# A change to a kernel

A Trainium2 kernel in raw Bass. Each change is traced through the code before it is run; then its result is given, and at the end why.

## The inputs

The reference program's inputs, by name, type and shape:

~~~text
x: float32 [50000, 128]
src: int32 [25000]
dst: int32 [25000]
L0_gnn_W1: float32 [128, 256]
L0_gnn_b1: float32 [256]
L0_gnn_W2: float32 [256, 128]
L0_gnn_b2: float32 [128]
L1_gnn_W_msg: float32 [128, 128]
L1_gnn_b_msg: float32 [128]
L1_gnn_W_att: float32 [256, 1]
L1_gnn_b_att: float32 [1]
L1_gnn_W_ih: float32 [384, 128]
L1_gnn_b_ih: float32 [384]
L1_gnn_W_hh: float32 [384, 128]
L1_gnn_b_hh: float32 [384]
L1_gnn_gamma: float32 [128]
L1_gnn_beta: float32 [128]
~~~

## The kernel

This version passes the check below. Parts that the changes do not touch are left out, as marked.

~~~python
from contextlib import ExitStack
import concourse.bass as bass
import numpy as np
from concourse import mybir
N = 50000
E = 25000
D = 128
P = 128
J = 4
GN = J * P
NG = -(-N // GN)
NP = NG * GN
NT = NG * J
TAIL = N - (NG - 1) * GN
U = 4
KEPT = 54
FREE = NG - KEPT
# ... lines 18 to 31 left out
AD_CHUNKS = [min(P, NT - at) for at in range(0, NT, P)]
# ... lines 33 to 47 left out
        self.cols = cols
# ... lines 49 to 56 left out
class Group:
    def __init__(self, i, c, kept=None, unroll=U):
        self.i, self.c, self.unroll = i, c, unroll
        self.index = i * unroll + c
        self.fixed = isinstance(i, int)
        self.kept = self.index >= FREE if self.fixed else kept
    def slot(self, k):
        return self.c % k
    def done(self):
        return self.i * self.unroll + (self.c + 1)
    def freed(self, k):
        return self.i * self.unroll + (self.c + 1 - k)
    def pairs(self):
        return self.i * (self.unroll // 2) + (self.c + 1) // 2
    def dma(self, k, n=1):
        return self.i * (16 * n * (self.unroll // k)) + 16 * n * (self.c // k + 1)
    def dma_freed(self, k, n=1):
        return self.i * (16 * n * (self.unroll // k)) + 16 * n * (self.c // k)
def groups_of_slot(u, k):
    return len(range(u, NG, k))
def wait_all_dmas(eng, slots, n=1, groups=NG):
    for u, sem in enumerate(slots):
        eng.wait_ge(sem, 16 * n * len(range(u, groups, len(slots))))
def wait(eng, sem, value):
    if isinstance(value, int) and value <= 0:
        return
    eng.wait_ge(sem, value)
def in_register(eng, value):
    return value if isinstance(value, int) else eng.to_reg(value)
def run_pass(eng, step, lag, kept_only=False, unroll=U):
    def at(i, u, kept=None):
        def group_of(stage_lag):
            g = Group(i, u - stage_lag, kept, unroll)
            return None if g.fixed and not (FREE if kept_only else 0) <= g.index < NG else g
        return group_of
    first, border, last = -(-(lag + unroll) // unroll), FREE // unroll, NG // unroll
    if not kept_only:
        for t in range(first * unroll):
            step(at(t // unroll, t % unroll))
        with eng.Fori(first, border) as i:
            for u in range(unroll):
                step(at(i, u, False))
    for t in range(border * unroll, (border + first) * unroll):
        step(at(t // unroll, t % unroll))
    with eng.Fori(border + first, last) as i:
        for u in range(unroll):
# ... lines 103 to 109 stand in the diff
            return ctx.enter_context(nc.sbuf_tensor(name, shape, dt))
        def sem(name):
            return ctx.enter_context(nc.semaphore(name))
        def sems(name, k):
            return [sem(f"{name}{u}") for u in range(k)]
        XP = nc.dram_tensor("XP", [NG, P, J * D], F32).ap()
        G2 = nc.dram_tensor("G2", [NG, P, J * D], F32).ap()
        MT = nc.dram_tensor("MT", [NG, P, J * DM], F32).ap()
        SUM = nc.dram_tensor("SUM", [NG, P, J * D], F32).ap()
        SUMM = nc.dram_tensor("SUMM", [NG, P, J * DM], F32).ap()
        OWN = nc.dram_tensor("OWN", [NG, P, J * D], F32).ap()
        YT = nc.dram_tensor("YT", [NG, P, GN], F32).ap()
# ... lines 122 to 135 stand in the diff
        ones = sb("ones", [P, P])
        after = sb("after", [P, P])
        iota_b = sb("iota_b", [P, BACK + WIDE])
        part_n = sb("part_n", [P, 1])
# ... lines 140 to 155 left out
        DINV = sb("DINV", [P, NT])
        DSQ = sb("DSQ", [P, NT])
# ... lines 158 to 200 left out
        def kept(g, at=0, n=GN):
            return keep[:, bass.ds((g.index - FREE) * GN + at, n)]
        spare = [tile[:].rearrange("p j d -> p (j d)") for tile in gath]
# ... lines 204 to 249 left out
        win_eq = after_steps[:, 0:(W + 1) * P].rearrange("p (w e) -> p w e", w=W + 1)
        first_steps.close()
        pages = several("page", 28, [P, J * DM])[::-1]
        def names(*counts):
# ... lines 254 to 260 stand in the diff
        c_y, c_ad, c_h, c_hn, c_a, c_r, c_z, c_t, (c_sq,) = names(4, 4, 4, 4, 2, 2, 2, 2, 1)
        c_sg = pages[25:27]
        o_h, o_y, o_t, o_o = names(4, 4, 4, 4)
        loaded = sem("loaded")
        w_loaded = sem("w_loaded")
        consts = sem("consts")
        oh_ready = sem("oh_ready")
        oh_used = sem("oh_used")
        steps_ready = sem("steps_ready")
        deg_plus = sem("deg_plus")
        rooted = sem("rooted")
        coarse = sem("coarse")
        c_rows = sem("c_rows")
        starts_sb = sem("starts_sb")
        windows = sem("windows")
        windows_f = sem("windows_f")
        windows_T = sem("windows_T")
        held_steps = sem("held_steps")
        run_steps = sem("run_steps")
        fold_steps = sem("fold_steps")
        dinv_ready = sem("dinv_ready")
        ready = sem("ready")
        dchain = sem("dchain")
        block = ctx.enter_context(nc.Block())
        gen = {k: sem("q_" + k) for k in "tables clear idx colT rows rows2 msg same prod att attd new out place total".split()}
        x_in, s_st = sems("x_in", 4), sems("s_st", 4)
# ... lines 287 to 294 stand in the diff
        h_st, ad_st = sems("h_st", 4), sem("ad_st")
        c_iny, c_ina, h_in = sems("c_iny", 4), sems("c_ina", 4), sems("h_in", 4)
        c_sgs, c_oh, c_agg, c_aT, c_pr, c_pz, c_pi, c_rs, c_zs, c_t1, c_t2, c_ns, c_ds, c_zd, c_hh, c_sqs = (
            sem("c_" + k) for k in "sg oh agg aT pr pz pi rs zs t1 t2 ns d zd hh sqs".split())
        bn_v, bn_r, bn_ok = sem("bn_v"), sem("bn_r"), sem("bn_ok")
        o_iny, o_st = sems("o_iny", 4), sems("o_st", 4)
        o_q, o_tr, o_s6, o_sd, o_dq, o_var, o_root, o_rs, o_oo = (sem("o_" + k) for k in "q tr s6 sd dq var root rs oo".split())
        W_LOADS = 15
        CONSTS = 15
        ROUND = 16 * FREE // 4
        def general_clear(sp, n, table, width, stored):
            flag = sp.value_load(slow_i[0:1, 0:1], min_val=0, max_val=1)
            with sp.If(flag > 0):
                stored()
                with sp.Fori(0, NG) as g:
                    sp.dma_start(table[bass.ds(g, 1)].rearrange("a p n -> (a p) n"), zeros[:, 0:J * width])\
                      .then_inc(gen["clear"], 16)
            stored()
        def general_pool(pool, n, rows, sums, width):
            q = gen
            flag = pool.value_load(slow_i[0:1, 0:1], min_val=0, max_val=1)
            with pool.If(flag > 0):
                pool.wait_ge(q["clear"], 16 * NG * (n + 1))
                last_row = pool.to_reg(NP - 1)
                with pool.Fori(0, ET) as t:
# ... lines 320 to 322 left out
                    pool.indirect_dma_start(e_msg[:, 0:width], None, rows, bass.IndirectOffsetOnAxis(ap=one_src[:, 0:1], axis=0),
                                            bounds_check=last_row, oob_is_err=False).then_inc(q["rows"], 16)
                    pool.indirect_dma_start(e_sum[:, 0:width], None, sums, bass.IndirectOffsetOnAxis(ap=one_tab[:, 0:1], axis=0),
                                            bounds_check=last_row, oob_is_err=False).then_inc(q["rows2"], 16)
                    if n == 2:
                        pool.indirect_dma_start(e_tgt[:, 0:width], None, rows, bass.IndirectOffsetOnAxis(ap=one_tab[:, 0:1], axis=0),
# ... lines 329 to 331 left out
                    pool.indirect_dma_start(sums, bass.IndirectOffsetOnAxis(ap=one_out[:, 0:1], axis=0), e_new[:, 0:width], None,
# ... lines 333 to 341 left out
        def general_tensor(pe, n, width):
            flag = pe.value_load(slow_i[0:1, 0:1], min_val=0, max_val=1)
            q = gen
            with pe.If(flag > 0):
                with pe.Fori(0, ET) as t:
                    pe.wait_ge(q["idx"], t + (n * ET + 1))
                    nc.tensor.transpose(bank[5][:, 0:P], e_col[:], ident[:]).then_inc(q["colT"], 1)
                    pe.wait_ge(q["same"], t + (n * ET + 1))
                    nc.tensor.matmul(bank[6][:, 0:width], e_same[:], e_msg[:, 0:width], start=True, stop=True).then_inc(q["prod"], 1)
        def general_vector(dve, n, width, link):
            flag = dve.value_load(slow_i[0:1, 0:1], min_val=0, max_val=1)
            q = gen
            with dve.If(flag > 0):
                with dve.Fori(0, ET) as t:
# ... lines 356 to 358 left out
                    nc.vector.tensor_scalar(e_col[:], ones[:], e_dstf[:, bass.ds(t, 1)], None, ALU.mult).then_inc(q["idx"], 1)
# ... lines 360 to 368 left out
                    dve.wait_ge(q["rows"], t * 16 + (16 * n * ET + 16))
# ... lines 370 to 388 left out
        def _(sp):
            sp.dma_start(dst_e[:], dst[0:EP].rearrange("(p k) -> p k", p=P)).then_inc(loaded, 16)
            sp.dma_start(src_e[:], src[0:EP].rearrange("(p k) -> p k", p=P)).then_inc(loaded, 16)
            for t, a in ((w1_sb, w1), (wih_sb, wih), (whh_sb, whh), (b1_sb, b1), (bih_sb, bih), (bhh_sb, bhh)):
                sp.dma_start(t[:], a).then_inc(w_loaded, 16)
            sp.dma_start(w2_sb[:], w2.rearrange("(k p) o -> p k o", k=2)).then_inc(w_loaded, 16)
            sp.dma_start(wm_sb[:], wmsg).then_inc(w_loaded, 16)
            sp.dma_start(watt_sb[:, 0:1], watt[0:D]).then_inc(w_loaded, 16)
            sp.dma_start(watt_sb[:, 1:2], watt[D:2 * D]).then_inc(w_loaded, 16)
            sp.dma_start(gb_sb[:, 0:1], gamma).then_inc(w_loaded, 16)
            sp.dma_start(gb_sb[:, 1:2], beta).then_inc(w_loaded, 16)
            sp.dma_start(batt_sb[:, 0:1], batt.partition_broadcast(P)).then_inc(w_loaded, 16)
            sp.dma_start(b2_row[:], b2.partition_broadcast(P)).then_inc(w_loaded, 16)
            sp.dma_start(bm_row[:], bmsg.partition_broadcast(P)).then_inc(w_loaded, 16)
            with sp.Fori(0, KEPT) as i:
                sp.dma_start(keep[:, bass.ds(i * GN, GN)], x[bass.ds(i + FREE, 1)].rearrange("a p n -> (a p) n")).then_inc(kept_in, 16)
            def scale(group_of):
                if (g := group_of(0)) and not g.kept:
                    k = g.slot(4)
                    wait(sp, s_done, g.freed(4))
                    sp.dma_start(s_x[k], group_of_table(x, g)).then_inc(x_in[k], 16)
                if g := group_of(3):
# ... lines 411 to 413 left out
                    if g.kept:
                        wait(sp, s_half, half)
                    sp.dma_start(group_of_table(XP, g), s_o[k]).then_inc(s_st[k], 16)
# ... lines 417 to 427 stand in the diff
                    wait(sp, a_gs, g.done())
                    sp.dma_start(group_of_table(G2, g), a_g[k]).then_inc(a_st[k], 16)
                    wait(sp, a_rs, g.done())
                    sp.dma_start(group_of_table(OWN, g), a_r[k]).then_inc(a_st[k], 16)
            run_pass(sp, conv, 6)
            general_clear(sp, 1, SUM, D, lambda: wait_all_dmas(sp, a_st, 2))
            def norm(group_of):
                if g := group_of(0):
                    k = g.slot(4)
                    wait(sp, n_zz, g.freed(4))
                    if g.fixed and g.index < 4:
                        wait(sp, n_agg, g.index)
                    sp.dma_start(n_r[k], group_of_table(OWN, g)).then_inc(n_in[k], 16)
                if g := group_of(6):
                    k = g.slot(4)
                    wait(sp, n_trc, g.done())
                    sp.dma_start(group_of_table(YT, g), n_T[k]).then_inc(n_yst[k], 16)
                if g := group_of(8):
                    k = g.slot(8)
                    wait(sp, n_mc, g.done())
                    sp.dma_start(group_of_table(MT, g), n_m[k][:]).then_inc(n_mst[k], 16)
                    if not g.kept:
                        wait(sp, n_hk, g.done())
                        sp.dma_start(group_of_table(HN, g), n_h[g.slot(4)]).then_inc(h_st[g.slot(4)], 16)
            run_pass(sp, norm, 8, unroll=8)
            sp.wait_ge(n_ad, 1)
            for q, rows in enumerate(AD_CHUNKS):
                sp.dma_start(ad_rows[q * P:q * P + rows, :], n_r[0][0:rows, q * P:(q + 1) * P]).then_inc(ad_st, 16)
            def stored():
                wait_all_dmas(sp, n_yst)
                wait_all_dmas(sp, n_mst)
                sp.wait_ge(ad_st, 16 * len(AD_CHUNKS))
                wait_all_dmas(sp, h_st, 1, FREE)
            general_clear(sp, 2, SUMM, DM, stored)
            def gru(group_of):
# ... lines 463 to 469 stand in the diff
                    wait(sp, c_ds, g.freed(4))
                    wait(sp, c_pz, g.freed(4))
                    sp.dma_start(c_y[k], group_of_table(YT, g)).then_inc(c_iny[k], 16)
                    if not g.kept:
                        wait(sp, c_t1, g.freed(4))
                        sp.dma_start(c_hn[k], group_of_table(HN, g)).then_inc(h_in[k], 16)
                if (g := group_of(7)) and not g.kept:
                    k = g.slot(4)
                    wait(sp, c_hh, g.done())
                    sp.dma_start(group_of_table(HT, g), c_h[k]).then_inc(h_st[k], 16)
            run_pass(sp, gru, 7)
            wait_all_dmas(sp, h_st, 2, FREE)
            sp.wait_ge(c_sqs, NG)
            def final(group_of):
                if g := group_of(0):
                    k = g.slot(4)
                    wait(sp, o_tr, g.freed(4))
                    if not g.kept:
                        wait(sp, o_q, g.freed(4))
                        sp.dma_start(o_h[k], group_of_table(HT, g)).then_inc(h_in[k], 16)
                    sp.dma_start(o_y[k], group_of_table(YT, g)).then_inc(o_iny[k], 16)
                if g := group_of(9):
                    k = g.slot(4)
                    wait(sp, o_oo, g.done())
                    sp.dma_start(group_of_table(out, g), o_o[k]).then_inc(o_st[k], 16)
            run_pass(sp, final, 9, unroll=8)
            wait_all_dmas(sp, o_st)
        @block.gpsimd
        def _(pool):
# ... lines 499 to 501 left out
            nc.gpsimd.iota(bound_c[:, 0:1], [[0, 1]], base=FAST_COLS[0][0], channel_multiplier=GN, **exact).then_inc(consts, 1)
            nc.gpsimd.iota(bound_c[:, 1:2], [[0, 1]], base=FAST_COLS[1][0], channel_multiplier=GN, **exact).then_inc(consts, 1)
            nc.gpsimd.iota(bound_c[:, 2:3], [[0, 1]], base=FAST_COLS[2][0], channel_multiplier=GN, **exact).then_inc(consts, 1)
            nc.gpsimd.iota(bound_r[:, 0, :], [[GN, NG]], base=FAST_COLS[0][0], channel_multiplier=0, **exact).then_inc(consts, 1)
            nc.gpsimd.iota(bound_r[:, 1, :], [[GN, NG]], base=FAST_COLS[1][0], channel_multiplier=0, **exact).then_inc(consts, 1)
            nc.gpsimd.iota(bound_r[:, 2, :], [[GN, NG]], base=FAST_COLS[2][0], channel_multiplier=0, **exact).then_inc(consts, 1)
# ... lines 508 to 520 left out
            for w in range(W):
                nc.gpsimd.indirect_dma_start(c_row[0:NG, w, :], None, dst[0:EP].rearrange("(a b) -> a b", b=ET),
                                             bass.IndirectOffsetOnAxis(ap=coarse_i[0:NG, w:w + 1], axis=0)).then_inc(c_rows, 16)
            pool.wait_ge(starts_sb, 1)
            for arr, win in ((src, win_src), (dst, win_dst)):
                flat = arr.rearrange("(a b) -> a b", b=1)
                for w in range(W):
                    nc.gpsimd.indirect_dma_start(win[0:NG, w, :], None, flat,
                                                 bass.IndirectOffsetOnAxis(ap=start_i[0:NG, w:w + 1], axis=0)).then_inc(windows, 16)
            def gathers(n, rows, sums, sums_by_row, width, used_rows, stored):
                flag = pool.value_load(slow_i[0:1, 0:1], min_val=0, max_val=1)
                with pool.If(flag < 1):
                    last_row = pool.to_reg(NP - 1)
                    stored()
                    for index in range(NG):
                        g = Group(index // U, index % U)
                        k = g.slot(4)
                        wait(pool, used_rows, g.freed(4))
                        for w in range(W):
                            at = w * NG + index
                            nc.gpsimd.indirect_dma_start(gath[k][:, w, 0:width], None, rows,
                                                         bass.IndirectOffsetOnAxis(ap=ROWI[:, at:at + 1], axis=0),
# ... lines 543 to 547 left out
                general_pool(pool, n, rows, sums_by_row, width)
                with pool.If(flag > 0):
                    for index in range(NG):
                        g = Group(index // U, index % U)
                        k = g.slot(4)
                        wait(pool, used_rows, g.freed(4))
                        nc.gpsimd.dma_start(gath[k][:, :, 0:width],
                                            sums[index].rearrange("p (j d) -> p j d", d=width)).then_inc(landed[k], 16)
# ... lines 556 to 559 left out
            def conv_rows_stored():
                wait_all_dmas(pool, a_st, 2)
                pool.wait_ge(a_agg, NG)
            def norm_rows_stored():
                wait_all_dmas(pool, n_yst)
# ... lines 565 to 570 stand in the diff
            pool.wait_ge(bn_ok, 2)
            for index in range(NG):
                g = Group(index // 8, index % 8, unroll=8)
                k = g.slot(4)
                if not g.kept:
                    wait(pool, h_in[k], g.dma(4) + ROUND)
                wait(pool, o_tr, g.freed(4))
                nc.gpsimd.tensor_scalar(o_t[k], kept(g) if g.kept else o_h[k], bn[:, 5:6], bn[:, 6:7],
                                        ALU.mult, ALU.add).then_inc(o_q, 1)
        @block.scalar
        def _(act):
# ... lines 582 to 593 left out
            act.wait_ge(dinv_ready, 1)
            act.wait_ge(kept_in, 16 * KEPT)
            def scale(group_of):
                if g := group_of(0):
                    k = g.slot(4)
                    if g.fixed and g.index == U - 1:
# ... lines 600 to 602 left out
                    if g.kept:
                        wait(act, s_half, g.freed(4) - FREE)
                    nc.scalar.activation(scl[k][:], DINV[:, bass.ds(g.index * J, J)], ACT.Copy).then_inc(s_dd, 1)
                    if not g.kept:
                        wait(act, x_in[k], g.dma(4))
                    wait(act, s_st[k], g.dma_freed(4))
                    wait(act, s_dd, g.done())
                    for j in range(3 if g.kept else 0, J):
                        own = slice(j * D, (j + 1) * D)
                        last = nc.scalar.activation(s_o[k][:, own], kept(g, j * D, D) if g.kept else s_x[k][:, own],
                                                    ACT.Copy, scale=scl[k][:, j:j + 1])
                    last.then_inc(s_done, 1)
# ... lines 615 to 625 stand in the diff
                    wait(act, a_hid, g.done())
# ... lines 627 to 643 stand in the diff
                    k = g.slot(4)
                    wait(act, n_var, g.done())
                    nc.scalar.activation(st_q[k][:], st_v[k][:], ACT.Sqrt, bias=eps_sb[:, 0:1], scale=1.0 / D).then_inc(n_root, 1)
                if g := group_of(3):
# ... lines 648 to 650 left out
                    for j in range(J):
                        last = nc.scalar.activation(n_m[g.slot(8)][:, j * DM:j * DM + D], n_z[k][:, j * D:(j + 1) * D], ACT.Identity,
                                                    bias=st_m[k][:, j:j + 1], scale=st_r[k][:, j:j + 1])
                    last.then_inc(n_yy, 1)
                if g := group_of(5):
# ... lines 656 to 659 left out
                    nc.scalar.activation(n_T[k], bank[2 + g.slot(2)][:], ACT.Copy).then_inc(n_trc, 1)
                if g := group_of(7):
                    k = g.slot(4)
                    wait(act, n_hn, g.done())
                    if not g.kept:
                        wait(act, h_st[k], g.dma_freed(4))
                    nc.scalar.activation(kept(g) if g.kept else n_h[k], bank[6 + g.slot(2)][:], ACT.Copy).then_inc(n_hk, 1)
            run_pass(act, norm, 7, unroll=8)
            act.wait_ge(n_zz, NG)
            act.wait_ge(n_adt, 1)
            nc.scalar.activation(n_r[0], bank[3][:], ACT.Copy).then_inc(n_ad, 1)
# ... lines 671 to 675 left out
            def gru(group_of, mode):
# ... lines 677 to 685 left out
                if g := group_of(2):
# ... lines 687 to 689 left out
                    nc.scalar.activation(c_a[k], bank[k][:], ACT.Copy).then_inc(c_aT, 1)
# ... lines 691 to 695 left out
                if g := group_of(0):
                    k = g.slot(4)
                    wait(act, c_ina[k], g.dma(4))
                    wait(act, landed[k], mode.gathered(2, g))
# ... lines 700 to 704 left out
                if g := group_of(5):
# ... lines 706 to 709 left out
                    nc.scalar.activation(c_sq[:, 0:n], kept(g, 0, n) if g.kept else c_h[k], ACT.Square,
                                         accum_out=hsq[:, bass.ds(g.index, 1)]).then_inc(c_sqs, 1)
# ... lines 712 to 721 left out
            def final(group_of):
                if (g := group_of(3)) and g.c % 2:
                    k = g.slot(8) // 2
                    wait(act, o_var, g.pairs())
                    nc.scalar.activation(p_q[k][:], p_v[k][:], ACT.Sqrt, bias=eps_sb[:, 0:1], scale=1.0 / D).then_inc(o_root, 1)
# ... lines 727 to 737 left out
        def _(dve):
# ... lines 739 to 753 left out
            def one_hots(n):
# ... lines 755 to 757 left out
                def one_hot_pairs(made, parts, width, pairs):
                    return nc.vector.tensor_tensor(made[:, slot, 0:pairs], col_h[:, 0:width, :].unsqueeze(1).to_broadcast([P, pairs, width, 2]),
                                                   parts[:, at:at + pairs, :].unsqueeze(2).to_broadcast([P, pairs, width, 2]), ALU.is_equal)
# ... lines 761 to 775 left out
            for w in range(W):
                link(nc.vector.scalar_tensor_tensor(c_less[q], c_rowf[q, w, :], bound_c[q, w:w + 1], ones[q, 0:1].to_broadcast([NG, ET]),
# ... lines 778 to 786 left out
            dve.wait_ge(deg_plus, 1)
            link(nc.vector.reciprocal(DINV[:], root[:]))
            link(nc.vector.tensor_tensor(t_a[:], DINV[:], DINV[:], ALU.mult))
            link(nc.vector.tensor_tensor(t_b[:], t_a[:], deg[:], ALU.mult))
# ... lines 791 to 797 stand in the diff
                link(nc.vector.tensor_scalar(tmp, of, 7, J - 1, ALU.logical_shift_right, ALU.bitwise_and))
                link(nc.vector.tensor_tensor(to, to, tmp, ALU.bitwise_or))
                link(nc.vector.tensor_scalar(tmp, of, 9, 9, ALU.logical_shift_right, ALU.logical_shift_left))
                link(nc.vector.tensor_tensor(to, to, tmp, ALU.bitwise_or))
            def per_window(col):
                return col[q].unsqueeze(2).to_broadcast([NG, W, P])
# ... lines 804 to 844 left out
            table_row(e_src[:], src_e[:], hi_i[:])
            table_row(e_dst[:], dst_e[:], hi_i[:])
            nc.vector.tensor_copy(e_rowf[:], e_dst[:])
            link(nc.vector.tensor_copy(e_dstf[:], dst_e[:]))
            for rows in (*gath, zeros, e_msg, e_sum, e_tgt):
                nc.vector.memset(rows[:], 0.0)
            nc.vector.memset(e_att[:], 0.0).then_inc(ready, 1)
            def scale(group_of):
                if g := group_of(0):
                    k = g.slot(4)
                    wait(dve, s_dd, g.done())
                    wait(dve, s_st[k], g.dma_freed(4))
                    for j in range(3):
                        last = nc.vector.tensor_scalar(s_o[k][:, j * D:(j + 1) * D], kept(g, j * D, D),
# ... lines 859 to 861 left out
            link(nc.vector.reciprocal(win_wd[q], win_q[q]))
            link(nc.vector.tensor_tensor(win_run[q], win_wd[q], win_wd[q], ALU.mult))
            link(nc.vector.tensor_tensor(win_run[q], win_run[q], win_deg[q], ALU.mult))
            link(nc.vector.tensor_scalar(win_run[q], win_run[q], -0.5, 1.5, ALU.mult, ALU.add))
# ... lines 866 to 871 stand in the diff
            with dve.If(flag > 0):
                nc.vector.tensor_copy(LOC[:], part_n[:, 0:1].to_broadcast([P, J * NG])).then_inc(gen["tables"], 1)
                nc.vector.tensor_copy(WD[:].rearrange("p (j g) -> p j g", j=J), DINV[:].rearrange("p (g j) -> p j g", j=J))\
# ... lines 875 to 878 left out
            row_b2 = b2_row[:].unsqueeze(1).to_broadcast([P, J, D])
            def by_tile(rows):
                return rows.rearrange("p (j d) -> p j d", j=J)
            def both_ways(step, lag, unroll=U):
                flag = dve.value_load(slow_i[0:1, 0:1], min_val=0, max_val=1)
                with dve.If(flag < 1):
                    run_pass(dve, lambda group_of: step(group_of, FAST), lag, unroll=unroll)
                with dve.If(flag > 0):
                    run_pass(dve, lambda group_of: step(group_of, SLOW), lag, unroll=unroll)
# ... lines 888 to 922 stand in the diff
                if g := group_of(2):
                    k = g.slot(4)
                    wait(dve, n_in[k], g.dma(4))
# ... lines 926 to 928 left out
                if g := group_of(0):
                    wait(dve, n_agg, g.freed(2))
                    for w, shift in enumerate(mode.shifts):
                        last = nc.vector.tensor_scalar(onehot[g.slot(2)][:, w * mode.wide:(w + 1) * mode.wide],
                                                       iota_b[:, BACK - shift:BACK - shift + mode.wide],
                                                       column(LOC, g, w), column(WD, g, w), ALU.is_equal, ALU.mult)
                    last.then_inc(n_oh, 1)
                if g := group_of(8):
# ... lines 937 to 939 left out
                    nc.vector.tensor_copy(AD_ALL[:, bass.ds(g.index * J, J)], both[:, :, 1:2].rearrange("p j a -> p (j a)"))
                    nc.vector.tensor_tensor(by_tile(n_m[g.slot(8)][:])[:, :, D:DM], both,
                                            batt_sb[:].unsqueeze(1).to_broadcast([P, J, 2]), ALU.add).then_inc(n_mc, 1)
# ... lines 943 to 953 left out
            def normaliser(g, e, s6, sd, rooted_, dq, var, rs):
# ... lines 955 to 959 left out
                if g:
                    k = g.slot(4)
                    wait(dve, s6, g.done())
                    part = [st6[k][:, :, n:n + 1].rearrange("p j a -> p (j a)") for n in range(6)]
                    nc.vector.tensor_tensor(st_d[k][:], part[1], part[4], ALU.subtract).then_inc(sd, 1)
                    nc.vector.tensor_tensor(st_s[k][:], part[1], part[4], ALU.add)
                    nc.vector.tensor_tensor(st_v[k][:], part[2], part[5], ALU.add)
# ... lines 967 to 970 left out
                    wait(dve, dq, e.done())
                    nc.vector.tensor_tensor(st_m[k][:], st_m[k][:], st_r[k][:], ALU.mult).then_inc(rs, 1)
                if g:
# ... lines 974 to 980 stand in the diff
            wait_all_dmas(dve, n_mst)
            wait_all_dmas(dve, h_st, 1, FREE)
            dve.wait_ge(n_hk, NG)
            def gru(group_of, mode):
                if g := group_of(1):
                    wait(dve, c_sgs, g.done())
                    wait(dve, c_agg, g.freed(2))
                    for w, (at, n) in enumerate(mode.cols):
# ... lines 989 to 992 left out
                if g := group_of(3):
                    k = g.slot(2)
                    wait(dve, c_rs, g.done())
                    if not g.kept:
                        wait(dve, h_in[g.slot(4)], g.dma(4))
                    nc.vector.scalar_tensor_tensor(c_t[k], kept(g) if g.kept else c_hn[g.slot(4)], bhh_sb[:, 2:3], c_r[k],
# ... lines 999 to 1002 left out
                if g := group_of(4):
# ... lines 1004 to 1010 left out
                    if not g.kept:
                        wait(dve, h_st[g.slot(4)], g.dma_freed(4) + ROUND)
                        wait(dve, c_sqs, g.freed(4))
                    n = TAIL if g.fixed and g.index == NG - 1 else GN
                    if n < GN:
                        nc.vector.tensor_tensor(kept(g, n, GN - n), c_r[k][:, n:GN], c_t[k][:, n:GN], ALU.add)
                    h = kept(g, 0, n) if g.kept else c_h[g.slot(4)]
                    nc.vector.scalar_tensor_tensor(h, c_r[k][:, 0:n], 1.0, c_t[k][:, 0:n], ALU.mult, ALU.add,
                                                   accum_out=hsum[:, bass.ds(g.index, 1)]).then_inc(c_hh, 1)
            both_ways(gru, 4)
# ... lines 1021 to 1034 left out
            def final(group_of):
# ... lines 1036 to 1051 left out
                if g:
# ... lines 1053 to 1055 left out
                    part = [pst6[k][:, :, n:n + 1].rearrange("p j a -> p (j a)") for n in range(6)]
                    nc.vector.tensor_tensor(p_d[k][:], part[1], part[4], ALU.subtract).then_inc(o_sd, 1)
# ... lines 1058 to 1071 left out
        def _(pe):
# ... lines 1073 to 1077 left out
            for n in range(BATCHES + 1):
# ... lines 1079 to 1081 left out
                for b in range(tested):
                    for c in range(2):
                        last = nc.tensor.matmul(bank[0][:, 0:NT], oh_lo[:, slot, b, :, c], oh_hi[:, slot, b, :, c],
                                                start=n == 0 and b + c == 0, stop=n == BATCHES and b == pairs - 1 and c == 1,
                                                skip_group_check=True)
                if tested < pairs:
                    pe.wait_ge(steps_ready, n + 1)
                for b in range(tested, pairs):
                    for c in range(2):
                        last = nc.tensor.matmul(bank[2][:, 0:NT + 1], oh_lo[:, slot, b, :, c], step_hi[:, slot, 2 * (b - tested) + c, 0:NT + 1],
                                                start=n == 0 and b == tested and c == 0, stop=n == BATCHES - 1 and b == pairs - 1 and c == 1,
                                                skip_group_check=True)
# ... lines 1094 to 1101 left out
            for win, b in ((win_sf, 3), (win_loc, 4)):
                for w in range(W):
                    last = nc.tensor.transpose(bank[b][:, w * NG:(w + 1) * NG], win[0:NG, w, :], ident[0:NG, 0:NG])
            last.then_inc(windows_T, 1)
            pe.wait_ge(fold_steps, 2)
            nc.tensor.transpose(bank[1][:, 0:D], wa_sb[:], ident[:]).then_inc(fold_steps, 1)
            pe.wait_ge(fold_steps, 4)
            nc.tensor.matmul(bank[6][:, 0:3 * D], waT_sb[:], wih_sb[:], start=True, stop=True).then_inc(fold_steps, 1)
            pe.wait_ge(run_steps, 3)
# ... lines 1111 to 1116 stand in the diff
            def both_ways(step, lag, unroll=U):
                flag = pe.value_load(slow_i[0:1, 0:1], min_val=0, max_val=1)
                with pe.If(flag < 1):
                    run_pass(pe, lambda group_of: step(group_of, FAST), lag, unroll=unroll)
                with pe.If(flag > 0):
                    run_pass(pe, lambda group_of: step(group_of, SLOW), lag, unroll=unroll)
# ... lines 1123 to 1138 stand in the diff
                    wait(pe, a_trc, g.done())
                    wait(pe, a_relu, g.freed(2))
                    for h in range(2):
                        last = nc.tensor.matmul(bank[2 + 2 * k + h][:], w1_sb[:, h * P:(h + 1) * P], a_T[k], start=True, stop=True)
                    last.then_inc(a_hid, 1)
                if g := group_of(3):
                    k = g.slot(2)
                    wait(pe, a_relu, g.done())
                    wait(pe, a_gs, g.freed(2))
                    for j in range(J):
                        for h, rows in enumerate((a_h0, a_h1)):
                            last = nc.tensor.matmul(bank[6 + k][:, j * D:(j + 1) * D], rows[k][:, j * P:(j + 1) * P],
                                                    w2_sb[:, h, :], start=(h == 0), stop=(h == 1))
                    last.then_inc(a_out, 1)
            both_ways(conv, 3)
            pe.wait_ge(a_gs, NG)
            general_tensor(pe, 1, D)
            def norm(group_of, mode):
                if g := group_of(0):
# ... lines 1158 to 1160 left out
                    wait(pe, landed[g.slot(4)], mode.gathered(1, g))
                    for j, parts in enumerate(mode.parts):
                        for i, (w, at) in enumerate(parts):
                            first = w * mode.wide + at
# ... lines 1165 to 1167 left out
                if g := group_of(4):
# ... lines 1169 to 1171 left out
                    for j in range(J):
                        last = nc.tensor.transpose(bank[2 + k][:, j * P:(j + 1) * P], n_m[g.slot(8)][:, j * DM:j * DM + D], ident[:])
# ... lines 1174 to 1191 left out
            def gru(group_of, mode):
                if g := group_of(3):
                    k = g.slot(2)
                    y, a = c_y[g.slot(4)], c_a[k]
                    wait(pe, c_iny[g.slot(4)], g.dma(4))
# ... lines 1197 to 1205 left out
                if g := group_of(1):
# ... lines 1207 to 1209 left out
                    wait(pe, landed[g.slot(4)], mode.gathered(2, g))
                    for w, (at, n) in enumerate(mode.cols):
# ... lines 1212 to 1214 left out
            both_ways(gru, 3)
            for gates in (c_aT, c_rs, c_t1, c_t2, c_zs):
                pe.wait_ge(gates, NG)
            def final(group_of):
                if g := group_of(1):
                    k = g.slot(4)
                    out_bank = bank[g.slot(8)]
                    wait(pe, o_iny[k], g.dma(4))
                    wait(pe, o_oo, g.freed(8))
                    for part in (o_y, o_t):
                        if part is o_t:
                            wait(pe, o_q, g.done())
                        for j in range(J):
                            tile = slice(j * P, (j + 1) * P)
                            last = nc.tensor.matmul(out_bank[:, tile], part[k][:, tile], ident[:], is_transpose=True,
                                                    start=part is o_y and j == 0, stop=part is o_t and j == J - 1,
# ... lines 1231 to 1250 stand in the diff
        "gamma": columns(a["gamma"]), "beta": columns(a["beta"]),
    }
    nc = bacc.Bacc("TRN2", target_bir_lowering=False, num_devices=1)
    args = [nc.dram_tensor(f"in_{k}", arrays[k].shape, mybir.dt.from_np(arrays[k].dtype), kind="ExternalInput").ap() for k in _INS]
    result = nc.dram_tensor("out_y", [NG, P, J * D], F32, kind="ExternalOutput").ap()
    build_gnn(nc, *args, result)
    r = run_bass_kernel_spmd(nc, [{f"in_{k}": np.ascontiguousarray(arrays[k]) for k in _INS}], core_ids=[0])
    y = r.results[0]["out_y"].reshape(NG, P, J, D).transpose(0, 2, 1, 3).reshape(NP, D)
    return np.ascontiguousarray(y[:N])
~~~

## The check

Each version is built for the chip and then run in the instruction-level simulator with its race detector on. The run must end, and the outputs must be finite and agree with the reference within bounds. A version can fail by a data race, a semaphore race, a deadlock, NaN or inf, wrong values, a read of memory that it has not written, or a refusal by the build. The simulator fills memory that was never written with NaN and refuses most reads of bytes that still belong to an earlier tile.

## Change 1, to the kernel above

~~~diff
--- before.py
+++ after.py
@@ -103,7 +103,7 @@
             step(at(i, u, True))
     for t in range(last * unroll, NG + lag):
         step(at(t // unroll, t % unroll))
-def build_gnn(nc, x, src, dst, w1, b1, w2, b2, wmsg, bmsg, watt, batt, wih, bih, whh, bhh, gamma, beta, out):
+def build_gnn(nc, x, xT, src, dst, w1, b1, w2, b2, wmsg, bmsg, watt, batt, wih, bih, whh, bhh, gamma, beta, out):
     ctx = ExitStack()
     with ctx:
         def sb(name, shape, dt=F32):
@@ -122,14 +122,18 @@
         HT = nc.dram_tensor("HT", [FREE, P, GN], F32).ap()
         HN = nc.dram_tensor("HN", [FREE, P, GN], F32).ap()
         AD = nc.dram_tensor("AD", [NG, J, P], F32).ap()
+        DQ = nc.dram_tensor("DQ", [NG, J, P], F32).ap()
         xp_rows = XP.rearrange("g p (j d) -> (g p j) d", d=D)
         g2_rows = G2.rearrange("g p (j d) -> (g p j) d", d=D)
         mt_rows = MT.rearrange("g p (j d) -> (g p j) d", d=DM)
         ad_rows = AD.rearrange("g j p -> (g j) p")
+        dq_rows = DQ.rearrange("g j p -> (g j) p")
         sum_rows = SUM.rearrange("g p (j d) -> (g p j) d", d=D)
         summ_rows = SUMM.rearrange("g p (j d) -> (g p j) d", d=DM)
         def group_of_table(table, g):
             return table[bass.ds(g.index, 1)].rearrange("a p n -> (a p) n")
+        def row_of_group(table, g):
+            return table[bass.ds(g.index, 1)].rearrange("a j p -> a (j p)").to_broadcast([P, GN])
         bank = [ctx.enter_context(nc.psum_tensor(f"bank{b}", [P, 512], F32)) for b in range(8)]
         bank_r, bank_n, bank_z = (bank[2], bank[6]), (bank[5], bank[7]), (bank[3], bank[4])
         ident = sb("ident", [P, P])
@@ -254,7 +258,7 @@
             left = iter(pages)
             return [[next(left)[:, 0:GN] for _ in range(n)] for n in counts]
         s_x, s_o = names(4, 4)
-        a_x, a_xb, a_s, a_T, a_h0, a_h1, a_g, a_r = names(4, 4, 2, 2, 2, 2, 4, 4)
+        a_x, a_xb, a_t, a_T, a_h0, a_h1, a_g, a_r, a_xt, a_dq = names(4, 4, 2, 2, 2, 2, 4, 4, 2, 2)
         n_r, n_z, n_T, n_h = names(4, 4, 4, 4)
         n_m = pages[18:26]
         AD_ALL = DSQ
@@ -287,8 +291,9 @@
         s_dd, s_done, s_half, kept_in = sem("s_dd"), sem("s_done"), sem("s_half"), sem("kept_in")
         landed = sems("landed", 4)
         a_st = sems("a_st", 4)
-        a_oh, a_agg, a_xbs, a_scaled, a_trc, a_hid, a_relu, a_out, a_gs, a_rs = (
-            sem("a_" + k) for k in "oh agg xb scaled trc hid relu out g r".split())
+        a_oh, a_agg, a_xbs, a_own, a_trc, a_hid, a_relu, a_out, a_gs, a_rs = (
+            sem("a_" + k) for k in "oh agg xb own trc hid relu out g r".split())
+        a_xin, dq_st = sems("a_xin", 2), sem("dq_st")
         n_in, n_yst, n_mst = sems("n_in", 4), sems("n_yst", 4), sems("n_mst", 8)
         n_oh, n_agg, n_zz, n_s6, n_sd, n_dq, n_var, n_root, n_rs, n_yy, n_tr, n_trc, n_mm, n_mc, n_adt, n_ad, n_hn, n_hk = (
             sem("n_" + k) for k in "oh agg zz s6 sd dq var root rs yy tr trc mm mc adt ad hn hk".split())
@@ -417,11 +422,16 @@
             run_pass(sp, scale, 3)
             sp.wait_ge(ready, 1)
             general_clear(sp, 0, SUM, D, lambda: wait_all_dmas(sp, s_st))
+            sp.wait_ge(dq_st, 16 * len(AD_CHUNKS))
             def conv(group_of):
+                if g := group_of(0):
+                    k = g.slot(2)
+                    wait(sp, a_own, g.freed(2))
+                    sp.dma_start(a_xt[k], group_of_table(xT, g)).then_inc(a_xin[k], 16)
+                    sp.dma_start(a_dq[k], row_of_group(DQ, g)).then_inc(a_xin[k], 16)
                 if (g := group_of(0)) and not g.kept:
                     k = g.slot(4)
-                    wait(sp, a_xbs, g.freed(4))
-                    wait(sp, a_scaled, g.index if g.fixed and g.index < 4 else g.freed(4))
+                    wait(sp, a_xbs, g.index if g.fixed and g.index < 4 else g.freed(4))
                     sp.dma_start(a_x[k], group_of_table(x, g)).then_inc(x_in[k], 16)
                 if g := group_of(6):
                     k = g.slot(4)
@@ -463,7 +473,7 @@
                 if g := group_of(0):
                     k = g.slot(4)
                     wait(sp, c_sgs, g.index if g.fixed and g.index < 4 else g.freed(4))
-                    sp.dma_start(c_ad[k], AD[bass.ds(g.index, 1)].rearrange("a j p -> a (j p)").to_broadcast([P, GN]))\
+                    sp.dma_start(c_ad[k], row_of_group(AD, g))\
                       .then_inc(c_ina[k], 16)
                 if g := group_of(2):
                     k = g.slot(4)
@@ -565,6 +575,10 @@
                 wait_all_dmas(pool, n_mst)
                 pool.wait_ge(n_agg, NG)
             pool.wait_ge(ready, 1)
+            pool.wait_ge(dinv_ready, 4)
+            for part, rows in enumerate(AD_CHUNKS):
+                nc.gpsimd.dma_start(dq_rows[part * P:part * P + rows, :], spare[3][0:rows, part * P:(part + 1) * P]).then_inc(dq_st, 16)
+            pool.wait_ge(dq_st, 16 * len(AD_CHUNKS))
             gathers(0, xp_rows, SUM, sum_rows, D, a_agg, scaled_rows_stored)
             gathers(1, g2_rows, SUM, sum_rows, D, n_agg, conv_rows_stored)
             gathers(2, mt_rows, SUMM, summ_rows, DM, c_agg, norm_rows_stored)
@@ -615,11 +629,6 @@
             run_pass(act, scale, 0)
             wait_all_dmas(act, s_st)
             def conv(group_of):
-                if g := group_of(2):
-                    k = g.slot(2)
-                    wait(act, a_agg, g.done())
-                    wait(act, a_hid, g.freed(2))
-                    nc.scalar.activation(a_T[k], bank[k][:], ACT.Copy).then_inc(a_trc, 1)
                 if g := group_of(3):
                     k = g.slot(2)
                     wait(act, a_out, g.freed(2))
@@ -627,17 +636,16 @@
                     for h, rows in enumerate((a_h0, a_h1)):
                         last = nc.scalar.activation(rows[k], bank[2 + 2 * k + h][:], ACT.Relu, bias=b1_sb[:, h:h + 1])
                     last.then_inc(a_relu, 1)
-                if g := group_of(0):
-                    k = g.slot(2)
-                    if not g.kept:
-                        wait(act, x_in[g.slot(4)], g.dma(4) + ROUND)
-                    wait(act, a_agg, g.freed(2))
+                if g := group_of(4):
+                    k = g.slot(4)
+                    wait(act, a_out, g.done())
+                    wait(act, a_st[k], g.dma_freed(4, 2))
                     for j in range(J):
                         own = slice(j * D, (j + 1) * D)
-                        last = nc.scalar.activation(a_s[k][:, own], kept(g, j * D, D) if g.kept else a_x[g.slot(4)][:, own],
-                                                    ACT.Copy, scale=DSQ[:, bass.ds(g.index * J + j, 1)])
-                    last.then_inc(a_scaled, 1)
-            run_pass(act, conv, 3)
+                        last = nc.scalar.activation(a_g[k][:, own], bank[6 + g.slot(2)][:, own], ACT.Copy,
+                                                    scale=DINV[:, bass.ds(g.index * J + j, 1)])
+                    last.then_inc(a_gs, 1)
+            run_pass(act, conv, 4)
             wait_all_dmas(act, a_st, 2)
             def norm(group_of):
                 if g := group_of(2):
@@ -791,7 +799,7 @@
             link(nc.vector.tensor_scalar(t_a[:], t_b[:], -0.5, 1.5, ALU.mult, ALU.add))
             nc.vector.tensor_tensor(DINV[:], DINV[:], t_a[:], ALU.mult).then_inc(dinv_ready, 1)
             dve.wait_ge(dinv_ready, 1)
-            nc.vector.tensor_tensor(DSQ[:], DINV[:], DINV[:], ALU.mult)
+            nc.vector.tensor_tensor(DSQ[:], DINV[:], DINV[:], ALU.mult).then_inc(dinv_ready, 1)
             dve.wait_ge(windows, 16 * 2 * W)
             def table_row(to, of, tmp):
                 link(nc.vector.tensor_scalar(to, of, P - 1, 2, ALU.bitwise_and, ALU.logical_shift_left))
@@ -866,6 +874,10 @@
             nc.vector.tensor_tensor(win_wd[q], win_wd[q], win_run[q], ALU.mult).then_inc(run_steps, 1)
             dve.wait_ge(run_steps, 4)
             link(nc.vector.tensor_copy(WD[:, 0:WT], bank[7][:, 0:WT]))
+            dve.wait_ge(dinv_ready, 3)
+            for part, rows in enumerate(AD_CHUNKS):
+                last = nc.vector.tensor_copy(spare[3][0:rows, part * P:(part + 1) * P], bank[2][0:rows, part * P:(part + 1) * P])
+            last.then_inc(dinv_ready, 1)
             dve.wait_ge(kept_in, 16 * KEPT)
             run_pass(dve, scale, 0, kept_only=True)
             flag = dve.value_load(slow_i[0:1, 0:1], min_val=0, max_val=1)
@@ -888,35 +900,40 @@
             def column(table, g, w):
                 return table[:, bass.ds(g.index + w * NG, 1)]
             def conv(group_of, mode):
+                if g := group_of(2):
+                    k = g.slot(2)
+                    wait(dve, a_own, g.done())
+                    wait(dve, a_agg, g.done())
+                    wait(dve, a_hid, g.freed(2))
+                    nc.vector.tensor_tensor(a_T[k], bank[k][:], a_t[k], ALU.add).then_inc(a_trc, 1)
                 if g := group_of(0):
                     wait(dve, a_agg, g.freed(2))
                     for w, (at, n) in enumerate(mode.cols):
                         last = nc.vector.tensor_scalar(onehot[g.slot(2)][:, at:at + n], iota_b[:, BACK:BACK + n],
                                                        column(LOC, g, w), column(WD, g, w), ALU.is_equal, ALU.mult)
                     last.then_inc(a_oh, 1)
-                if g := group_of(4):
-                    k = g.slot(4)
-                    wait(dve, a_out, g.done())
-                    wait(dve, a_st[k], g.dma_freed(4, 2))
-                    nc.vector.tensor_tensor(by_tile(a_g[k]), by_tile(bank[6 + g.slot(2)][:]),
-                                            DINV[:, bass.ds(g.index * J, J)].unsqueeze(2).to_broadcast([P, J, D]),
-                                            ALU.mult).then_inc(a_gs, 1)
                 if g := group_of(1):
-                    k = g.slot(4)
-                    if not g.kept:
-                        wait(dve, x_in[k], g.dma(4) + ROUND)
-                    wait(dve, a_rs, g.freed(4))
-                    nc.vector.tensor_tensor(by_tile(a_xb[k]), by_tile(kept(g) if g.kept else a_x[k]), row_b2, ALU.add).then_inc(a_xbs, 1)
-                if g := group_of(4):
+                    k = g.slot(2)
+                    wait(dve, a_xin[k], g.dma(2, 2))
+                    wait(dve, a_trc, g.freed(2))
+                    nc.vector.tensor_tensor(a_t[k], a_xt[k], a_dq[k], ALU.mult).then_inc(a_own, 1)
+                if g := group_of(5):
                     k = g.slot(4)
                     wait(dve, a_xbs, g.done())
                     wait(dve, a_gs, g.done())
+                    wait(dve, a_st[k], g.dma_freed(4, 2))
                     for j in range(J):
                         own = slice(j * D, (j + 1) * D)
                         last = nc.vector.scalar_tensor_tensor(a_r[k][:, own], a_g[k][:, own], DINV[:, bass.ds(g.index * J + j, 1)],
                                                               a_xb[k][:, own], ALU.mult, ALU.add)
                     last.then_inc(a_rs, 1)
-            both_ways(conv, 4)
+                if g := group_of(1):
+                    k = g.slot(4)
+                    if not g.kept:
+                        wait(dve, x_in[k], g.dma(4) + ROUND)
+                    wait(dve, a_rs, g.freed(4))
+                    nc.vector.tensor_tensor(by_tile(a_xb[k]), by_tile(kept(g) if g.kept else a_x[k]), row_b2, ALU.add).then_inc(a_xbs, 1)
+            both_ways(conv, 5)
             general_vector(dve, 1, D, link)
             wait_all_dmas(dve, a_st, 2)
             def norm(group_of, mode):
@@ -974,7 +991,6 @@
                     k = g.slot(4)
                     wait(dve, sd, g.i * (2 * g.unroll) + (2 * g.c + 2))
                     nc.vector.scalar_tensor_tensor(st_v[k][:], st_d[k][:], D / 4.0, st_v[k][:], ALU.mult, ALU.add).then_inc(var, 1)
-            dve.wait_ge(a_scaled, NG)
             both_ways(norm, 8, unroll=8)
             general_vector(dve, 2, DM, link)
             wait_all_dmas(dve, n_yst)
@@ -1111,6 +1127,10 @@
             for w in range(W):
                 last = nc.tensor.transpose(bank[7][:, w * NG:(w + 1) * NG], win_wd[0:NG, w, :], ident[0:NG, 0:NG])
             last.then_inc(run_steps, 1)
+            pe.wait_ge(dinv_ready, 2)
+            for part, rows in enumerate(AD_CHUNKS):
+                last = nc.tensor.transpose(bank[2][0:rows, part * P:(part + 1) * P], DSQ[:, part * P:part * P + rows], ident[:])
+            last.then_inc(dinv_ready, 1)
             pe.wait_ge(fold_steps, 6)
             pe.wait_ge(ready, 1)
             general_tensor(pe, 0, D)
@@ -1123,16 +1143,12 @@
             def conv(group_of, mode):
                 if g := group_of(1):
                     k = g.slot(2)
-                    wait(pe, a_scaled, g.done())
                     wait(pe, a_trc, g.freed(2))
-                    for j in range(J):
-                        nc.tensor.matmul(bank[k][:, j * P:(j + 1) * P], a_s[k][:, j * D:(j + 1) * D], ident[:], is_transpose=True,
-                                         start=(j == 0), stop=False, skip_group_check=True)
                     wait(pe, a_oh, g.done())
                     wait(pe, landed[g.slot(4)], mode.gathered(0, g))
                     for w, (at, n) in enumerate(mode.cols):
                         last = nc.tensor.matmul(bank[k][:, at:at + n], gath[g.slot(4)][:, w, 0:D], onehot[k][:, at:at + n],
-                                                start=False, stop=(w == len(mode.cols) - 1), skip_group_check=True)
+                                                start=True, stop=True)
                     last.then_inc(a_agg, 1)
                 if g := group_of(2):
                     k = g.slot(2)
@@ -1231,20 +1247,21 @@
                                                     skip_group_check=True)
                     last.then_inc(o_tr, 1)
             run_pass(pe, final, 1, unroll=8)
-_INS = ["x", "src", "dst", "W1", "b1", "W2", "b2", "W_msg", "b_msg", "W_att", "b_att", "W_ih", "b_ih", "W_hh", "b_hh", "gamma", "beta"]
+_INS = ["x", "xT", "src", "dst", "W1", "b1", "W2", "b2", "W_msg", "b_msg", "W_att", "b_att", "W_ih", "b_ih", "W_hh", "b_hh", "gamma", "beta"]
 def kernel(**inputs):
     import concourse.bacc as bacc
     from concourse.bass_utils import run_bass_kernel_spmd
     a = {k.split("gnn_")[-1]: np.asarray(v) for k, v in inputs.items()}
     x = np.zeros((NP, D), a["x"].dtype)
     x[:N] = a["x"]
+    xT = np.ascontiguousarray(x.reshape(NG, GN, D).transpose(0, 2, 1))
     x = np.ascontiguousarray(x.reshape(NG, J, P, D).transpose(0, 2, 1, 3)).reshape(NG, P, J * D)
     src, dst = np.zeros(EL, a["src"].dtype), np.full(EL, PAD_DST, a["dst"].dtype)
     src[:E], dst[:E] = a["src"], a["dst"]
     def columns(v):
         return np.ascontiguousarray(v.reshape(-1, P).T)
     arrays = {
-        "x": x, "src": src, "dst": dst, "W1": a["W1"], "b1": columns(a["b1"]), "W2": a["W2"], "b2": a["b2"],
+        "x": x, "xT": xT, "src": src, "dst": dst, "W1": a["W1"], "b1": columns(a["b1"]), "W2": a["W2"], "b2": a["b2"],
         "W_msg": a["W_msg"], "b_msg": a["b_msg"], "W_att": a["W_att"], "b_att": a["b_att"],
         "W_ih": np.ascontiguousarray(a["W_ih"].T), "b_ih": columns(a["b_ih"]),
         "W_hh": np.ascontiguousarray(a["W_hh"].T), "b_hh": columns(a["b_hh"]),
~~~

### Trace

1. Hunks in order. `build_gnn` gains `xT`. DRAM table `DQ`, views `dq_rows`, helper `row_of_group`. Page list: `a_s` becomes `a_t`, new `a_xt`, `a_dq` (2 each). Semaphores: `a_scaled` becomes `a_own`, new `a_xin` (2), `dq_st`. SP: waits `dq_st`, loads `a_xt`/`a_dq`, regates `a_x`. SP gru: helper only. Pool: stores `spare[3]` to `DQ`. ACT conv: drops `a_T` and `a_s`, takes `a_g`; lag 4. DVE: `DSQ` increments `dinv_ready`; copies bank 2 to `spare[3]`; conv rewritten, lag 5; `a_scaled` wait removed before norm. PE: transposes of `DSQ` to bank 2; the conv aggregate loses its transposes and uses `start=True`. Host: `xT`.

2. Pages: 4+4+2+2+2+2+4+4+2+2 = 28, and `several("page", 28, ...)` gives 28, so `next(left)` never runs out. Pages: a_x 0-3, a_xb 4-7, a_t 8-9, a_T 10-11, a_h0 12-13, a_h1 14-15, a_g 16-19, a_r 20-23, a_xt 24-25, a_dq 26-27. There is no SBUF growth. Three more semaphores on about 156 stays below the 256 on the core that the Trainium skill gives in its "Key Constraints", of which some are reserved.

3. Do pages 24-27 overlie first-step scratch that is still live? They are now written in conv. SP writes them only after `sp.wait_ge(dq_st, 64)`; that needs Pool's `dinv_ready` 4, which DVE raises after `run_steps` 4 and the linked `WD` copy. PE's `win_wd` transposes precede its own `dinv_ready` increment. The printed scratch readers are therefore done. The exact overlay is in left-out lines.

4. The `dinv_ready` chain: DVE 1 (DINV), DVE 2 (DSQ), PE waits 2 and raises 3, DVE waits 3 and raises 4, Pool waits 4. Each level has a single possible incrementer, and ACT's wait of 1 is met by DINV. For a cycle, PE would have to need something after DVE's wait. PE has run only up to `run_steps` 4, which DVE already waited for, and needs `dinv_ready` 2, raised long before. The chain advances.

5. Transposes: NG = 98, NT = 392, chunks 128, 128, 128, 8. For the last, `DSQ[:, 384:392]` is [128, 8], identity is 128x128 and the output is `bank[2][0:8, 384:512]`. Shapes agree. Row r, column part*128+p of `spare[3]` holds DSQ[p, part*128+r]; `dq_rows` row g*4+j then holds that column for every p. `row_of_group` flattens (j p), giving node j*128+p of the group. Each transpose has its own columns and nothing accumulates, so repeated flag clearing loses no data.

6. Bank 2: earlier it held the step counts. They feed `deg`, then DINV and `DSQ`, all before the `dinv_ready` 2 that PE waits for at this point. Its next writer is conv group 0's hidden matmul, after `wait(pe, a_trc, 1)`, a DVE increment later in DVE's queue than the copy. Ordered both ways.

7. `spare[3]` is `gath[3]`. DVE memset it earlier, with linked waits between. DVE copies 512 columns; Pool's DMA sources are exactly the written rows. Pool waits `dq_st` 64 (four DMAs, full total) before any gather writes `gath[3]`. Does leftover DQ content matter where a gather skips a row? It is finite, like the zeros it replaced, and the one-hot weight for such an entry must already be zero. No NaN enters.

8. Host data: `x.reshape(NG, GN, D).transpose(0, 2, 1)` gives [98, 128, 512], column n = node g*512+n, the same node order as step 5. The padded nodes are zero. `_INS` order and the signature both put `xT` after `x`. The math: a_T = sum + xT*dinv^2 replaces the transposed x*DSQ. Equal.

9. Aggregate with `start=True` per window: could two windows overlap in columns? `onehot[k][:, at:at + n]` is one tile written window by window, so an overlap would have overwritten one-hots already; they are disjoint. Could a column be uncovered? Such a node's incoming edges would have had no window before, and the values of `mode.cols` themselves are in left-out lines; the same list served every destination in the passing kernel. The Trainium skill's PSUM page says `first_mm` clears bits over the bank, not data, so window 0's columns survive window 1's start. No matmul accumulates later.

10. `a_xin`: two DMAs of 16 per group, two slots. Group 0: `dma(2,2)` = 32; group 2: 64; group 5 (i=1, c=1): 64+32 = 96, slot 1's third group. Correct. In the loop with u=0 and lag 1: c=-1, i*64+0; for i=3 that is group 11, slot 1's sixth, 192. Correct. Reload waits `a_own` freed(2): group 2 waits 1, so group 0's read is finished before either page is overwritten.

11. `a_t[k]` is overwritten after `a_trc` freed(2), read by DVE after `a_own`. `a_T[k]` is overwritten after `a_hid` freed(2). `bank[k]` is reused by PE after `a_trc` freed(2), now the DVE add. The add takes one PSUM and one SBUF input, which is allowed.

12. `a_g` now comes from ACT: it waits `a_out`, then `a_st` dma_freed(4,2). That count includes the OWN store, issued after `a_rs`, so DVE's read of the old `a_g` is covered too. PE reuses bank 6+k after `a_gs` freed(2), and ACT reads that same slot. DVE's `a_r` has its own `a_st` wait and `a_gs`.

13. `a_xb` order in tick t: a_rs(t-5) first, then xb(t-1), which waits a_rs >= t-4, satisfied by t-5 just issued. With the old order after lag 5 this would have hung; the moved block closes it. First trips: group 0 needs a value <= 0, skipped.

14. Deadlock by tick. SP t needs a_own through t-2 (DVE t-1) and, early, a_xbs t (group t-1, DVE t). DVE t before xb needs agg(t-2) (PE t-1), xT(t-1) (SP t-1), a_gs(t-5) (ACT t-1), stores of t-9 (SP t-3). PE t needs a_trc(t-2) (DVE t) and a_relu(t-3) (ACT t). ACT t needs a_hid(t-3) (PE t-1), a_out(t-4) (PE t-1), stores t-8 (SP t-2). SP's store t-6 needs a_rs (DVE t-1). Within a tick the edges run DVE to SP and DVE to PE, ACT to PE; no return edge. No cycle. Last trip: group 97 gets a_rs at tick 102 and SP stores it at 103; lag 6 suffices.

15. `run_pass` with lag 5: first = 3, border 11, fixed ticks 44-55, loop from 14: smallest group 56-5 = 51, kept. The first loop's largest is 43, not kept. Right.

16. Removed waits. DVE's `a_scaled` wait guarded `DSQ`, aliased by `AD_ALL`; its reader is now PE, ordered by `dinv_ready` 3. `a_x` loads lost `a_scaled`, but ACT no longer reads `a_x`. SP's `n_r[0]` over `a_x[0]` follows a_rs = 98. ACT writing `n_m`, `n_T` and `keep` follows all `a_st`, hence the stores of a_r and all DVE reads of a_t, a_g, a_xt and xb. `n_m[6..7]` over a_xt is covered this way.

17. `a_xb` over `s_o`: group 0's `x_in` wait follows `general_clear`'s unconditional `stored()`, so the XP stores are complete.

18. Weighing: every new handoff traced has a wait in both directions, and layouts agree. The riskiest new access is the use of `gath[3]` as staging for `DQ`, closed by `pool.wait_ge(dq_st, 16 * len(AD_CHUNKS))` before the gathers. What remains is unseen scratch overlay and bank 2 use. The forecast is that it should pass.

Verdict before the run: it passes the check (chance of passing: 86 in 100).

### Result

The version passed the check. It also gave the right result on a Trainium2 chip.

## Why change 1 passed

A near version deadlocked:

~~~text
DeadlockException: Deadlock detected!
simulate(): machine quiescent with 29 timeline(s) still parked — deadlock:
  core 0 I-18395: parked on SemWait { wait: SyncWait { sync_type: semaphore, id: 115, ant_name: Some("run_steps"), wait_mode: sem_ge_imm, wait_value: Some(3), wait_reg: None }, receive_overhead_ns: 29 }
  core 0 I-192: parked on SemWait { wait: SyncWait { sync_type: semaphore, id: 145, ant_name: Some("s_half"), wait_mode: sem_ge_imm, wait_value: Some(1), wait_reg: None }, receive_overhead_ns: 0 }
[cut]
~~~

From that version to this one:

~~~diff
--- before.py
+++ after.py
@@ -858,8 +858,4 @@
                 nc.vector.memset(rows[:], 0.0)
             nc.vector.memset(e_att[:], 0.0).then_inc(ready, 1)
-            dve.wait_ge(dinv_ready, 3)
-            for part, rows in enumerate(AD_CHUNKS):
-                last = nc.vector.tensor_copy(spare[3][0:rows, part * P:(part + 1) * P], bank[2][0:rows, part * P:(part + 1) * P])
-            last.then_inc(dinv_ready, 1)
             def scale(group_of):
                 if g := group_of(0):
@@ -879,4 +875,8 @@
             dve.wait_ge(run_steps, 4)
             link(nc.vector.tensor_copy(WD[:, 0:WT], bank[7][:, 0:WT]))
+            dve.wait_ge(dinv_ready, 3)
+            for part, rows in enumerate(AD_CHUNKS):
+                last = nc.vector.tensor_copy(spare[3][0:rows, part * P:(part + 1) * P], bank[2][0:rows, part * P:(part + 1) * P])
+            last.then_inc(dinv_ready, 1)
             dve.wait_ge(kept_in, 16 * KEPT)
             run_pass(dve, scale, 0, kept_only=True)
@@ -918,10 +918,4 @@
                     wait(dve, a_trc, g.freed(2))
                     nc.vector.tensor_tensor(a_t[k], a_xt[k], a_dq[k], ALU.mult).then_inc(a_own, 1)
-                if g := group_of(1):
-                    k = g.slot(4)
-                    if not g.kept:
-                        wait(dve, x_in[k], g.dma(4) + ROUND)
-                    wait(dve, a_rs, g.freed(4))
-                    nc.vector.tensor_tensor(by_tile(a_xb[k]), by_tile(kept(g) if g.kept else a_x[k]), row_b2, ALU.add).then_inc(a_xbs, 1)
                 if g := group_of(5):
                     k = g.slot(4)
@@ -934,4 +928,10 @@
                                                               a_xb[k][:, own], ALU.mult, ALU.add)
                     last.then_inc(a_rs, 1)
+                if g := group_of(1):
+                    k = g.slot(4)
+                    if not g.kept:
+                        wait(dve, x_in[k], g.dma(4) + ROUND)
+                    wait(dve, a_rs, g.freed(4))
+                    nc.vector.tensor_tensor(by_tile(a_xb[k]), by_tile(kept(g) if g.kept else a_x[k]), row_b2, ALU.add).then_inc(a_xbs, 1)
             both_ways(conv, 5)
             general_vector(dve, 1, D, link)
~~~

The place most easily broken is the order of the new `DQ` handoff on the Vector queue. PE raises `dinv_ready` to 3 only after `pe.wait_ge(run_steps, 3)` and the `win_wd` transposes. The Vector instruction that PE waits for is `nc.vector.tensor_tensor(win_wd[q], ...).then_inc(run_steps, 1)`.

In the near version `dve.wait_ge(dinv_ready, 3)` stood in front of that instruction. Vector waited for PE and PE for Vector. The message shows the PE side, `run_steps` at `Some(3)`. The wait on `s_half` at 1 is likely a scale-pass consumer starved by the same stall, since the kept scale pass comes later on Vector. The earlier `run_steps` increments are left out.

Here the block follows `dve.wait_ge(run_steps, 4)`, so PE has passed its wait and needs only `dinv_ready` 2, which Vector raised earlier.

The near version also had a second ordering fault, which its run did not reach (not run alone). In tick t, `a_xb` of group t-1 waits for `a_rs` t-4, and the increment for group t-5 stood later on the same queue. The passing version puts the `a_r` block first.

The rule comes from the code and the message: a queue must not wait for an increment that depends on its own later instruction.

The trace in hindsight. Steps 4 and 13 decided it: the first follows `dinv_ready` against `run_steps`, the second gives the `a_rs` order and predicts the hang of the old order. Their numbers recount correctly: t-4 against group t-5, and the chain 1 to 4. Step 14's tick edges and step 10's 32, 64, 96 and 192 hold as well.

Step 2's "about 156" semaphores has no printed total behind it. Steps 3, 6 and 9 rest partly on left-out lines: the scratch overlay, the earlier readers of bank 2 and `mode.cols`. Step 7's zero weight for a skipped row is an inference. For the tested input, the simulator pass settles the first three there, and the correct chip result agrees.

To carry over. When a cross-engine handoff is inserted into a setup chain or a pipelined step, list what the partner engine must pass before it can signal, and check that none of it depends on a later instruction of the waiting queue. For a reused slot, compare the awaited count with the increments already issued in that tick.
